# A change to a kernel

A Trainium2 kernel in raw Bass. Each change is traced through the code before it is run; then its result is given, and at the end why.

## The inputs

From the reference program:

~~~python
kernel_name = 'mk_adaln_d1_jaxref_r8_4039b0'
~~~

The reference program's inputs, by name, type and shape:

~~~text
L0_attn_x: float32 [8, 1024, 128]
L0_attn_qkv_w: float32 [128, 384]
L0_attn_qkv_b: float32 [384]
L0_attn_out_w: float32 [128, 128]
L0_attn_out_b: float32 [128]
L0_attn_proj: float32 [16, 8, 64]
L0_ffn_gate_w: float32 [8, 128]
L0_ffn_gate_b: float32 [8]
L0_ffn_expert_bias: float32 [8]
L0_ffn_w1: float32 [8, 128, 512]
L0_ffn_b1: float32 [8, 512]
L0_ffn_w2: float32 [8, 512, 128]
L0_ffn_b2: float32 [8, 128]
L0_c: float32 [8, 128]
L0_wmod: float32 [128, 768]
~~~

## The kernel

This version passes the check below. Parts that the changes do not touch are left out, as marked.

~~~python
from contextlib import ExitStack
import concourse.bass as bass
from concourse import mybir
P = 128
BATCH, SEQ, E = 8, 1024, 128
HEADS, HD, FEAT = 16, 8, 64
EXPERTS, DFF = 8, 512
CHUNKS = DFF // P
TOKENS = BATCH * SEQ
TILES = TOKENS // P
UNROLL = 4
GROUPS = TILES // UNROLL
PER_BATCH = SEQ // P
PAIRS = HEADS // 2
HW = HD + 1
WIN = 32
VH = 2 * HW
VW = HEADS * VH + 8
PARTS = 3
ROWS2 = 2 * HD
SLOT_A, SLOT_W = (0, 1, 2, 0, 1, 0), (0, 0, 0, 1, 1, 2)
STACK = len(SLOT_A) * ROWS2
SW = PAIRS * VH + 16
REGION = TOKENS + P
RW = 400
COL_X, COL_G, COL_ID = E, 2 * E, 3 * E
FTILES = TILES + EXPERTS
FUNROLL = 8
NOWHERE = 16384.0
EPS_LN, EPS_NORM = 1e-5, 1e-6
BIG = 3.0e38
# ... lines 32 to 35 left out
ALU = mybir.AluOpType
ACT = mybir.ActivationFunctionType
AX = mybir.AxisListType
def wait(eng, sem, value):
    if isinstance(value, int) and value <= 0:
        return
    eng.wait_ge(sem, value)
def adaln_block(nc, x, qkv_w, qkv_b, out_w, out_b, proj, gate_w, gate_b, expert_bias, w1, b1, w2, b2, c, wmod, out):
    ctx = ExitStack()
    with ctx:
        def sb(name, shape, dt=F32):
            return ctx.enter_context(nc.sbuf_tensor(name, shape, dt))
        def pb(name, shape):
            return ctx.enter_context(nc.psum_tensor(name, shape, F32))
        def sem(name):
            return ctx.enter_context(nc.semaphore(name))
        parts_dram = nc.dram_tensor("parts_dram", [2, PAIRS, PARTS, ROWS2, 2 * P], BF16).ap()
        dispatch = nc.dram_tensor("dispatch", [EXPERTS * REGION, RW], F32).ap()
# ... lines 54 to 63 left out
        before = sb("before", [P, EXPERTS, EXPERTS])
# ... lines 65 to 71 left out
        qb_col = sb("qb_col", [P, 1])
        kb_col = sb("kb_col", [P, 1])
        vb_row = sb("vb_row", [P, E])
        ob_row = sb("ob_row", [P, E])
        wo_sb = sb("wo_sb", [P, E])
        proj_st = sb("proj_st", [STACK, PAIRS, P], BF16)
        slot_of_part = sb("slot_of_part", [STACK, PARTS])
        gw_nat = sb("gw_nat", [EXPERTS, E])
        gwT = sb("gwT", [P, EXPERTS])
        gb_row = sb("gb_row", [P, EXPERTS])
        eb_row = sb("eb_row", [P, EXPERTS])
        gbias = sb("gbias", [P, EXPERTS])
        w1_sb = sb("w1_sb", [P, EXPERTS, DFF])
        w2_sb = sb("w2_sb", [P, EXPERTS, CHUNKS * E])
        b1_col = sb("b1_col", [P, CHUNKS, EXPERTS])
        b2_row = sb("b2_row", [P, EXPERTS, E])
        c_sb = sb("c_sb", [BATCH, E])
        c_tmp = sb("c_tmp", [BATCH, 3, E])
        cT = sb("cT", [P, BATCH])
        mod_rows = sb("mod_rows", [BATCH, 6, E])
        mod_bc = sb("mod_bc", [P, GROUPS, 3, E])
        saT = sb("saT", [P, BATCH, 2])
        caT = sb("caT", [P, BATCH, 2])
        wo_g = sb("wo_g", [P, GROUPS, E])
        ob_g = sb("ob_g", [P, GROUPS, E])
        x_in = [sb(f"x_in{k}", [P, E]) for k in range(4)]
        stats1, mv1, std1, xn1 = sb("stats1", [P, 6]), sb("mv1", [P, 2]), sb("std1", [P, 2]), sb("xn1", [P, 2, E])
        hT = sb("hT", [P, P])
# ... lines 100 to 103 left out
        kf = [sb(f"kf{k}", [P, HEADS * FEAT]) for k in range(2)]
# ... lines 105 to 126 left out
        n_f, n_i, n_s = sb("n_f", [P, EXPERTS]), sb("n_i", [P, EXPERTS], I32), sb("n_s", [P, EXPERTS], I32)
        n_t, t_begin, t_end, t_off = (sb(n, [P, EXPERTS]) for n in ("n_t", "t_begin", "t_end", "t_off"))
        ee = sb("ee", [P, EXPERTS, EXPERTS])
        sel_a, sel_b, sel = (kf_blk[:, :, :, :].rearrange("p j h t -> p (j h t)")[:, k * 640:k * 640 + FTILES * EXPERTS]
                             .rearrange("p (j e) -> p j e", e=EXPERTS) for k in range(3))
        valid, rows_f, exps_f, nowhere = (sb(n, [P, FTILES]) for n in ("valid", "rows_f", "exps_f", "nowhere"))
        rows_a, rows_b = sb("rows_a", [P, FTILES]), sb("rows_b", [P, FTILES])
        rows_i, exps_i = sb("rows_i", [P, FTILES], I32), sb("exps_i", [P, FTILES], I32)
        pad_at = sb("pad_at", [P, EXPERTS], U32)
        xt = [sb(f"xt{k}", [P, RW]) for k in range(4)]
        xt += [qfT[k // 2][:, :, :].rearrange("p j t -> p (j t)")[:, (k % 2) * RW:(k % 2 + 1) * RW] for k in range(FUNROLL - 4)]
        xtT = sb("xtT", [P, 2, P])
        w1_now = [kf[k][:, 0:DFF] for k in range(2)]
        hidT = [scoresT[:, CHUNKS * k:CHUNKS * k + CHUNKS, :] for k in range(2)]
        y1, y2 = sb("y1", [P, 2, E]), sb("y2", [P, 2, E])
        res = [kf_blk[:, k, 0, :] for k in range(FUNROLL)]
        res_i = [sb(f"res_i{k}", [P, 1], U32) for k in range(FUNROLL)]
        ring = pb("ring", [P, 4, 512])
        o_ps = pb("o_ps", [P, 512])
        f_ps = pb("f_ps", [P, 2, 512])
        m_ps = pb("m_ps", [P, 512])
        s = {n: sem(n) for n in (
            "waited", "weights_in", "proj_in", "split_act", "split_pool", "parts_out", "stack0", "stack1", "ffn_weights_in", "pool_consts", "dve_setup", "pe_setup", "act_setup", "pool_setup",
            "x_in0", "x_in1", "x_in2", "x_in3", "ln1_steps", "std1_done", "xT_ready", "hT_done", "qkv_ready",
            "qk_done", "v_done", "s_ready", "s_masked", "q_ready", "q_done", "k_ready", "k_lo_done", "k_hi_done",
# ... lines 152 to 161 left out
        stored = [s[f"out{k}"] for k in range(FUNROLL)]
        N_W, N_PROJ = 11, 2 * len(SLOT_A)
        N_FFN_LOADS = 2 + CHUNKS + EXPERTS
        SETUP_ZERO = 2
        SETUP_SILU, SETUP_CT, SETUP_ROWS = 45, 47, 59
        SETUP_DONE = SETUP_ROWS + 2 + 3 * BATCH
        PADS_KNOWN, TABLES_DONE = 1, 22
        x_t = x.rearrange("b (n p) e -> (b n) p e", p=P).rearrange("t p e -> (t p) e")
        out_rows = out.rearrange("b s e -> (b s) e")
        def steps(engine, body, first, last):
            lo, hi = 1, GROUPS - 1
            for n in range(first, lo * UNROLL):
                body(n, n // UNROLL, n % UNROLL, lambda k, n=n: 0 <= n + k < TILES)
            with engine.Fori(lo, hi) as i:
                for u in range(UNROLL):
                    body(i * UNROLL + u, i, u, lambda k: True)
            for n in range(hi * UNROLL, last + 1):
                body(n, n // UNROLL, n % UNROLL, lambda k, n=n: 0 <= n + k < TILES)
        def ffn_steps(engine, body):
            last = FTILES // FUNROLL - 1
            for m in range(-2, FUNROLL):
                body(m, m // FUNROLL, m % FUNROLL, lambda k, m=m: 0 <= m + k < FTILES)
            with engine.Fori(1, last) as i:
                for u in range(FUNROLL):
                    body(i * FUNROLL + u, i, u, lambda k: True)
            for m in range(last * FUNROLL, FTILES):
                body(m, m // FUNROLL, m % FUNROLL, lambda k, m=m: 0 <= m + k < FTILES)
        def y_ps(k):
            return o_ps[:, 0:E] if k == 0 else f_ps[:, 0, 0:E]
        def hid_ps(k, q):
            return ring[:, 2 * k + q // 2, (q % 2) * P:(q % 2 + 1) * P]
        def turn2(n, gr, u):
            return n // 2 + 1 if isinstance(n, int) else 2 * gr + u // 2 + 1
        def settled(eng):
            eng.sem_inc(s["waited"], 1)
        FIRST, LAST = -3, TILES + 2
        block = ctx.enter_context(nc.Block())
        @block.sync
        def _(sp):
            def load(dst, src, signal):
                sp.dma_start(dst, src).then_inc(s[signal], 16)
            load(c_sb[:, :], c, "weights_in")
            load(wmod_sb[:, :], wmod, "weights_in")
# ... lines 205 to 209 left out
            load(gb_row[:, :], gate_b[None, :].to_broadcast([P, EXPERTS]), "weights_in")
            load(eb_row[:, :], expert_bias[None, :].to_broadcast([P, EXPERTS]), "weights_in")
            with nc.allow_non_contiguous_dma(reason="bias columns"):
                load(qb_col[:, :], qkv_b[0:E][:, None], "weights_in")
                load(kb_col[:, :], qkv_b[E:2 * E][:, None], "weights_in")
            for t in range(4):
                sp.dma_start(x_in[t][:, :], x_t[t * P:(t + 1) * P, :]).then_inc(x_loaded[t], 16)
            sp.wait_ge(s["dve_setup"], SETUP_ZERO)
            for k in range(len(SLOT_A)):
                for h in range(2):
                    load(proj_f[k * ROWS2 + h * HD:k * ROWS2 + (h + 1) * HD, :, h * FEAT:(h + 1) * FEAT],
                         proj.rearrange("(j h) d m -> h d j m", h=2)[h], "proj_in")
            load(w1_sb[:, :, :], w1.rearrange("e d f -> d e f"), "ffn_weights_in")
            for e in range(EXPERTS):
                load(w2_sb[:, e, :].rearrange("p (c d) -> p c d", c=CHUNKS),
                     w2[e, :, :].rearrange("(c p) d -> p c d", p=P), "ffn_weights_in")
            with nc.allow_non_contiguous_dma(reason="bias columns"):
                for q in range(CHUNKS):
                    load(b1_col[:, q, :], b1[:, q * P:(q + 1) * P].rearrange("e p -> p e"), "ffn_weights_in")
            load(b2_row[:, :, :], b2.rearrange("e f -> (e f)")[None, :].to_broadcast([P, EXPERTS * E])
                 .rearrange("p (e f) -> p e f", e=EXPERTS), "ffn_weights_in")
            def step(n, gr, u, exists):
                t_now = n + 4
                if exists(4) and not (isinstance(n, int) and t_now < 4):
                    sp.wait_ge(s["ln1_steps"], 4 * n + 4)
                    settled(sp)
                    sp.wait_ge(s["xg_done"], n + 1)
                    settled(sp)
                    sp.dma_start(x_in[u][:, :], x_t[bass.ds(t_now * P, P), :]).then_inc(x_loaded[u], 16)
                if exists(2):
                    t, par = n + 2, u % 2
                    wait(sp, stacked[par], turn2(n, gr, u) * 48)
                    for k, (signal, value) in enumerate((("split_act", 2 * t + 1), ("split_act", 2 * t + 2), ("split_pool", 2 * t + 2))):
                        sp.wait_ge(s[signal], value)
                        if k == 0:
                            settled(sp)
                        sp.dma_start(parts_dram[par, :, k, :, :],
                                     parts[par][:, k, :, :].rearrange("p q t -> p (q t)")).then_inc(s["parts_out"], 16)
                    settled(sp)
                    sp.wait_ge(s["parts_out"], 48 * t + 48)
                    settled(sp)
                    wait(sp, s["kf_ready"], 2 * n + 2)
                    for rows, first in ((3, 0), (2, 3), (1, 5)):
                        sp.dma_start(stack[par][first * ROWS2:(first + rows) * ROWS2, :, :, :].rearrange("p j q t -> p j (q t)"),
                                     parts_dram[par, :, 0:rows, :, :].rearrange("j k r c -> (k r) j c")).then_inc(stacked[par], 16)
            steps(sp, step, FIRST, LAST)
            sp.wait_ge(s["table_steps"], TABLES_DONE)
            for k in range(4):
                sp.wait_ge(scattered[k], 16 * GROUPS)
            sp.wait_ge(s["pads_out"], 16 * EXPERTS)
            def load_rows(j, u):
                settled(sp)
                at = sp.value_load(rows_i[0:1, bass.ds(j, 1)], min_val=0, max_val=EXPERTS * REGION - P)
                sp.dma_start(xt[u][:, :], dispatch[bass.ds(at, P), :]).then_inc(xt_loaded[u], 16)
            for u in range(FUNROLL):
                load_rows(u, u)
            with sp.Fori(1, FTILES // FUNROLL) as i:
                for u in range(FUNROLL):
                    sp.wait_ge(s["res_done"], (i - 1) * FUNROLL + u + 1)
                    settled(sp)
                    load_rows(i * FUNROLL + u, u)
        @block.gpsimd
        def _(pool):
            g = nc.gpsimd
            g.memset(slot_of_part[:, :], 1.0).then_inc(s["pool_consts"], 1)
            g.memset(ident[:, :], 0.0).then_inc(s["pool_consts"], 1)
            g.memset(causal[:, :], 1.0).then_inc(s["pool_consts"], 1)
            g.memset(earlier[:, :], 1.0).then_inc(s["pool_consts"], 1)
            g.memset(batch_sel[:, :, :], 0.0).then_inc(s["pool_consts"], 1)
            g.memset(before[:, :, :], 1.0).then_inc(s["pool_consts"], 1)
            g.memset(ones[:, :], 1.0).then_inc(s["pool_consts"], 1)
            pool.wait_ge(s["pool_consts"], 7)
            for k, (first, end) in enumerate(((0, 48), (48, 80), (80, 96))):
                g.affine_select(out=slot_of_part[:, k:k + 1], in_=slot_of_part[:, k:k + 1], compare_op=ALU.is_ge, fill=0.0,
                                base=-first, pattern=[[0, 1]], channel_multiplier=1).then_inc(s["pool_consts"], 1)
                pool.wait_ge(s["pool_consts"], 8 + 2 * k)
                g.affine_select(out=slot_of_part[:, k:k + 1], in_=slot_of_part[:, k:k + 1], compare_op=ALU.is_gt, fill=0.0,
                                base=end, pattern=[[0, 1]], channel_multiplier=-1).then_inc(s["pool_consts"], 1)
# ... lines 288 to 295 left out
            g.affine_select(out=before[:, :, :], in_=before[:, :, :], compare_op=ALU.is_gt, fill=0.0, base=0,
                            pattern=[[1, EXPERTS], [-1, EXPERTS]], channel_multiplier=0).then_inc(s["pool_consts"], 1)
            g.iota(iota_i[:, 0:FTILES], pattern=[[1, FTILES]], base=0, channel_multiplier=0).then_inc(s["pool_consts"], 1)
            g.iota(iota_i[:, 80:88], pattern=[[-1, EXPERTS]], base=EXPERTS, channel_multiplier=0).then_inc(s["pool_consts"], 1)
            g.iota(iota_i[:, 88:96], pattern=[[REGION, EXPERTS]], base=0, channel_multiplier=0).then_inc(s["pool_consts"], 1)
            g.iota(iota_i[:, 96:97], pattern=[[1, 1]], base=0, channel_multiplier=1).then_inc(s["pool_consts"], 1)
            g.iota(iota_i[:, 128:128 + TILES], pattern=[[P, TILES]], base=0, channel_multiplier=1).then_inc(s["pool_consts"], 1)
            pool.wait_ge(s["dve_setup"], SETUP_DONE)
            def step(n, gr, u, exists):
                def grp(k):
                    return gr + (u + k) // 4
                if exists(1):
                    t, k = n + 1, (u + 1) % 4
                    pool.wait_ge(x_loaded[k], 16 * (grp(1) + 1))
                    wait(pool, s["ln2_steps"], 5 * (n - 3) + 1)
                    settled(pool)
                    g.tensor_tensor(xg[:, k, :], x_in[k][:, :], ob_g[:, grp(1), :], ALU.add).then_inc(s["xg_done"], 1)
                if exists(2):
                    t, par = n + 2, u % 2
                    wait(pool, s["split_pool"], 2 * t)
                    pool.wait_ge(s["split_act"], 2 * t + 1)
                    g.tensor_tensor(split_r[:, :, :], qkT[:, par, :, :], parts[par][:, 0, :, :],
                                    ALU.subtract).then_inc(s["split_pool"], 1)
                    pool.wait_ge(s["split_act"], 2 * t + 2)
                    g.tensor_tensor(parts[par][:, 2, :, :], split_r[:, :, :], parts[par][:, 1, :, :],
                                    ALU.subtract).then_inc(s["split_pool"], 1)
                if exists(-1):
                    t, k = n - 1, (u - 1) % 4
                    wait(pool, scattered[k], 16 * grp(-1))
                    settled(pool)
                    g.tensor_copy(stage[k][:, COL_G:COL_G + E], mod_bc[:, grp(-1), 2, :]).then_inc(s["payload_done"], 1)
                    g.tensor_copy(stage[k][:, COL_ID:COL_ID + 1], token_no[:, bass.ds(t, 1)]).then_inc(s["payload_done"], 1)
                    wait(pool, s["h_steps"], 2 * t)
                    pool.wait_ge(s["ln2_steps"], 5 * t + 5)
                    settled(pool)
                    g.tensor_tensor(h_tmp[:, :], xn2[:, :], mod_bc[:, grp(-1), 1, :], ALU.mult).then_inc(s["h_steps"], 1)
                    pool.wait_ge(s["h_steps"], 2 * t + 1)
                    settled(pool)
                    g.tensor_tensor(stage[k][:, 0:E], h_tmp[:, :], mod_bc[:, grp(-1), 0, :],
                                    ALU.add).then_inc(s["h_steps"], 1)
                if exists(-3):
                    t, k = n - 3, (u - 3) % 4
                    pool.wait_ge(s["rank_steps"], 4 * t + 4)
                    pool.wait_ge(s["h_steps"], 2 * t + 2)
                    pool.wait_ge(s["payload_done"], 2 * t + 2)
                    pool.wait_ge(s["ln2_steps"], 5 * t + 1)
                    settled(pool)
                    g.indirect_dma_start(out=dispatch[:, :], out_offset=bass.IndirectOffsetOnAxis(ap=slot_i[k][:, 0:1], axis=0),
                                         in_=stage[k][:, :], in_offset=None).then_inc(scattered[k], 16)
            steps(pool, step, FIRST, LAST)
            pool.wait_ge(s["table_steps"], PADS_KNOWN)
            for e in range(EXPERTS):
                g.indirect_dma_start(out=dispatch[:, :], out_offset=bass.IndirectOffsetOnAxis(ap=pad_at[:, e:e + 1], axis=0),
                                     in_=pad_rows[:, :], in_offset=None).then_inc(s["pads_out"], 16)
            def finish(j, u, i):
                wait(pool, stored[u], 16 * i)
                pool.wait_ge(s["y_steps"], 3 * j + 3)
                g.tensor_tensor(res[u][:, :], y2[:, u % 2, :], xt[u][:, COL_X:COL_X + E], ALU.add).then_inc(s["res_done"], 1)
                pool.wait_ge(s["res_done"], j + 1)
                settled(pool)
                g.indirect_dma_start(out=out_rows, out_offset=bass.IndirectOffsetOnAxis(ap=res_i[u][:, 0:1], axis=0),
                                     in_=res[u][:, :], in_offset=None, bounds_check=TOKENS - 1,
                                     oob_is_err=False).then_inc(stored[u], 16)
            for u in range(FUNROLL):
                finish(u, u, 0)
            with pool.Fori(1, FTILES // FUNROLL) as i:
                for u in range(FUNROLL):
                    finish(i * FUNROLL + u, u, i)
            for u in range(FUNROLL):
                pool.wait_ge(stored[u], 16 * (FTILES // FUNROLL))
        @block.scalar
        def _(act):
            a = nc.scalar
            act.wait_ge(s["weights_in"], 16 * N_W)
            a.activation(c_tmp[:, 0, :], c_sb[:, :], ACT.Exp, scale=-1.0).then_inc(s["act_setup"], 1)
            def step(n, gr, u, exists):
                def grp(k):
                    return gr + (u + k) // 4
                if exists(2):
# ... lines 375 to 379 left out
                    a.activation(hT[:, :], m_ps[:, 0:P], ACT.Identity, scale=caT_g(b2_),
                                 bias=saT_g(b2_)).then_inc(s["hT_done"], 1)
                    act.wait_ge(s["qkv_ready"], t + 1)
                    wait(act, s["split_pool"], 2 * n + 1)
                    a.activation(qkT[:, u % 2, 0, :], m_ps[:, 0:P], ACT.Identity, bias=qb_col[:, 0:1]).then_inc(s["qk_done"], 1)
                    a.activation(qkT[:, u % 2, 1, :], m_ps[:, P:2 * P], ACT.Identity, bias=kb_col[:, 0:1]).then_inc(s["qk_done"], 1)
                if exists(2):
                    t, par = n + 2, u % 2
                    wait(act, s["parts_out"], 48 * n + 48)
                    act.wait_ge(s["qk_done"], 2 * t + 2)
                    a.activation(parts[par][:, 0, :, :], qkT[:, par, :, :], ACT.Copy).then_inc(s["split_act"], 1)
                if exists(3):
                    act.wait_ge(s["ln1_steps"], 4 * (n + 3) + 2)
                    a.activation(std1[:, 0:1], mv1[:, 1:2], ACT.Sqrt, bias=eps_ln[:, 0:1]).then_inc(s["std1_done"], 1)
                if exists(2):
                    t, par = n + 2, u % 2
                    act.wait_ge(s["split_pool"], 2 * t + 1)
                    a.activation(parts[par][:, 1, :, :], split_r[:, :, :], ACT.Copy).then_inc(s["split_act"], 1)
                base = 2 * (u + 1)
                if exists(1):
                    t, par = n + 1, (u + 1) % 2
                    wait(act, s["o_ready"], n + 1 - 1)
                    for h in range(2):
                        act.wait_ge(s["q_ready"], 2 * t + h + 1)
                        a.activation(qfT[par][:, 4 * h:4 * h + 4, :],
                                     ring[:, (base + 4 + h) % 4, :].rearrange("p (j t) -> p j t", j=4),
                                     ACT.Relu).then_inc(s["q_done"], 1)
                if exists(-1):
                    act.wait_ge(s["onT_ready"], n)
                    wait(act, s["proj_ready"], n - 1)
                    a.activation(onT[:, :], m_ps[:, 0:P], ACT.Copy).then_inc(s["onT_done"], 1)
                if exists(1):
                    t = n + 1
                    wait(act, s["s_ready"], 4 * n + 4)
                    for h in range(2):
                        act.wait_ge(s["k_ready"], 2 * t + h + 1)
                        a.activation(kf_blk[0:FEAT, 4 * h:4 * h + 4, 0, :],
                                     ring[0:FEAT, (base + 6 + h) % 4, :].rearrange("p (j t) -> p j t", j=4),
                                     ACT.Relu).then_inc(s["k_lo_done"], 1)
                if exists(-2):
                    act.wait_ge(s["h2T_ready"], n - 1)
                    wait(act, s["gate_ready"], n - 2)
                    a.activation(h2T[:, :], m_ps[:, 0:P], ACT.Copy).then_inc(s["h2T_done"], 1)
                if exists(-1):
                    act.wait_ge(s["ln2_steps"], 5 * (n - 1) + 3)
                    a.activation(std2[:, 0:1], mv2[:, 1:2], ACT.Sqrt, bias=eps_ln[:, 0:1]).then_inc(s["std2_done"], 1)
                if exists(0):
                    act.wait_ge(s["o_ready"], n + 1)
                    wait(act, s["oT_ready"], n - 1)
                    a.activation(o_sb[u % 2][:, :], o_ps[:, 0:2 * P], ACT.Copy).then_inc(s["o_copied"], 1)
                    act.wait_ge(s["state_turned"], n + 1)
                    turned = f_ps[:, 1, 0:2 * P].rearrange("p (j c) -> p j c", c=WIN)
                    new = state[(u + 1) % 2][:, 0:PAIRS * VH].rearrange("p (j c) -> p j c", c=VH)
                    for h in range(2):
                        a.activation(new[FEAT * h:FEAT * h + FEAT, :, HW * h:HW * h + HW],
                                     turned[FEAT * h:FEAT * h + FEAT, :, VH * h:VH * h + HW],
                                     ACT.Copy).then_inc(s["state_done"], 1)
                if exists(1):
                    t, par = n + 1, (u + 1) % 2
                    wait(act, s["f_ready"], n + 1 - 1)
                    for h in range(2):
                        act.wait_ge(s["kf_ready"], 2 * t + h + 1)
                        a.activation(kf[par][:, 512 * h:512 * h + 512], ring[:, (base + 8 + h) % 4, :],
                                     ACT.Relu).then_inc(s["kf_done"], 1)
            def caT_g(i):
                return caT[:, :, :].rearrange("p b k -> p (b k)")[:, bass.ds(i, 1)]
            def saT_g(i):
                return saT[:, :, :].rearrange("p b k -> p (b k)")[:, bass.ds(i, 1)]
            act.wait_ge(s["dve_setup"], SETUP_DONE)
            steps(act, step, FIRST, LAST)
            def ffn(m, gr, u, exists):
                if exists(2):
                    act.wait_ge(s["xtT_ready"], m + 3)
                    wait(act, s["hid_ready"], m + 1)
                    a.activation(xtT[:, u % 2, :], m_ps[:, 0:P], ACT.Copy).then_inc(s["xtT_done"], 1)
                    e = act.value_load(exps_i[0:1, bass.ds(m + 2, 1)], min_val=0, max_val=EXPERTS - 1)
                    a.activation(w1_now[u % 2], w1_sb[:, e, :], ACT.Copy).then_inc(s["w1_set"], 1)
                if exists(1):
                    k = (u + 1) % 2
                    e = act.value_load(exps_i[0:1, bass.ds(m + 1, 1)], min_val=0, max_val=EXPERTS - 1)
                    act.wait_ge(s["hid_ready"], m + 2)
                    wait(act, s["y_ready"], m)
                    settled(act)
                    for q in range(CHUNKS // 2):
                        a.activation(hidT[k][:, q, :], hid_ps(k, q), ACT.Relu,
                                     bias=b1_col[:, q, bass.ds(e, 1)]).then_inc(s["hid_lo_done"], 1)
            act.wait_ge(s["table_steps"], TABLES_DONE)
            act.wait_ge(s["ffn_weights_in"], 16 * N_FFN_LOADS)
            ffn_steps(act, ffn)
        @block.vector
        def _(dve):
            v = nc.vector
            count = [0]
            def setup(ins, chained=True):
                count[0] += 1
                ins.then_inc(s["dve_setup"], 1)
                if chained:
                    dve.wait_ge(s["dve_setup"], count[0])
# ... lines 478 to 554 left out
            def step(n, gr, u, exists):
                def grp(k):
                    return gr + (u + k) // 4
                base = 2 * (u + 1)
                def mask(k):
                    dve.wait_ge(s["s_ready"], 4 * n + k + 1)
                    v.tensor_tensor(scoresT[:, 4 * k:4 * k + 4, :],
                                    ring[:, (base + k) % 4, :].rearrange("p (j t) -> p j t", j=4),
                                    causal[:, None, :].to_broadcast([P, 4, P]), ALU.mult).then_inc(s["s_masked"], 1)
                def high_keys(k):
                    dve.wait_ge(s["k_ready"], 2 * (n + 1) + k + 1)
                    v.tensor_scalar(kf_blk[FEAT:P, 4 * k:4 * k + 4, 1, :],
                                    ring[FEAT:P, (base + 6 + k) % 4, :].rearrange("p (j t) -> p j t", j=4),
                                    0.0, None, ALU.max).then_inc(s["k_hi_done"], 1)
# ... lines 569 to 661 left out
                if exists(-3):
                    t, k = n - 3, (u - 3) % 4
                    v.tensor_tensor_reduce(out=pos_m[:, :], in0=pos[:, :], in1=onehot[:, :], scale=1.0, scalar=0.0,
                                           op0=ALU.mult, op1=ALU.add, accum_out=slot[:, 0:1]).then_inc(s["rank_steps"], 1)
                if exists(-2):
                    t = n - 2
# ... lines 668 to 674 left out
                if exists(-2):
                    t = n - 2
                    dve.wait_ge(s["gate_steps"], 5 * t + 2)
                    v.scalar_tensor_tensor(out=score[:, :], in0=logits[:, :], scalar=top[:, 0:1], in1=expert_rank[:, :],
                                           op0=ALU.is_equal, op1=ALU.mult).then_inc(s["gate_steps"], 1)
                    dve.wait_ge(s["gate_steps"], 5 * t + 3)
                    v.reduce_max(best[:, :], score[:, :], AX.X).then_inc(s["gate_steps"], 1)
# ... lines 682 to 685 left out
            def table(ins):
                n_table[0] += 1
                ins.then_inc(s["table_steps"], 1)
                dve.wait_ge(s["table_steps"], n_table[0])
# ... lines 690 to 702 left out
            def over(a):
                return a[:, None, :].to_broadcast([P, FTILES, EXPERTS])
# ... lines 705 to 708 left out
            table(v.tensor_tensor(sel_a[:, :, :], sel[:, :, :], over(t_off[:, :]), ALU.mult))
            table(v.reduce_sum(rows_f[:, :], sel_a[:, :, :], AX.X))
            table(v.tensor_tensor(sel_b[:, :, :], sel[:, :, :], over(expert_no[:, :]), ALU.mult))
            table(v.reduce_sum(exps_f[:, :], sel_b[:, :, :], AX.X))
            table(v.scalar_tensor_tensor(out=rows_a[:, :], in0=tile_no[:, :], scalar=float(P), in1=valid[:, :],
                                         op0=ALU.mult, op1=ALU.mult))
            table(v.tensor_tensor(rows_b[:, :], rows_a[:, :], rows_f[:, :], ALU.add))
            table(v.tensor_copy(rows_i[:, :], rows_b[:, :]))
            table(v.tensor_copy(exps_i[:, :], exps_f[:, :]))
            table(v.tensor_scalar(nowhere[:, :], valid[:, :], -NOWHERE, NOWHERE, ALU.mult, ALU.add))
            assert n_table[0] == TABLES_DONE, n_table[0]
            def ffn(m, gr, u, exists):
                if exists(1):
                    e = dve.value_load(exps_i[0:1, bass.ds(m + 1, 1)], min_val=0, max_val=EXPERTS - 1)
                    k = (u + 1) % 2
                    dve.wait_ge(s["hid_ready"], m + 2)
                    wait(dve, s["y_ready"], m)
                    for q in range(CHUNKS // 2, CHUNKS):
                        v.tensor_scalar(hidT[k][:, q, :], hid_ps(k, q),
                                        b1_col[:, q, bass.ds(e, 1)], 0.0, ALU.add, ALU.max).then_inc(s["hid_hi_done"], 1)
                if exists(0):
                    k = u % 2
                    e = dve.value_load(exps_i[0:1, bass.ds(m, 1)], min_val=0, max_val=EXPERTS - 1)
                    wait(dve, stored[u], 16 * gr)
                    v.tensor_scalar(res_i[u][:, :], xt[u][:, COL_ID:COL_ID + 1], nowhere[:, bass.ds(m, 1)], None,
                                    ALU.add).then_inc(s["res_i_done"], 1)
                    dve.wait_ge(s["y_ready"], m + 1)
                    wait(dve, s["res_done"], m - 1)
                    v.tensor_tensor(y1[:, k, :], y_ps(k), b2_row[:, e, :], ALU.add).then_inc(s["y_steps"], 1)
                    dve.wait_ge(s["y_steps"], 3 * m + 1)
                    dve.wait_ge(s["res_i_done"], m + 1)
                    v.tensor_tensor(y2[:, k, :], y1[:, k, :], xt[u][:, COL_G:COL_G + E], ALU.mult).then_inc(s["y_steps"], 2)
            dve.wait_ge(s["ffn_weights_in"], 16 * N_FFN_LOADS)
            ffn_steps(dve, ffn)
        @block.tensor
        def _(pe):
            mm = nc.tensor.matmul
            def tp(dst, src, n_part=P):
                return nc.tensor.transpose(dst, src, ident[0:n_part, 0:n_part])
            pe.wait_ge(s["pool_consts"], 23)
            pe.wait_ge(s["dve_setup"], SETUP_SILU)
            tp(m_ps[:, 0:BATCH], c_sb[:, :], BATCH).then_inc(s["pe_setup"], 1)
            tp(m_ps[:, 8:8 + EXPERTS], gw_nat[:, :], EXPERTS).then_inc(s["pe_setup"], 1)
            pe.wait_ge(s["dve_setup"], SETUP_CT)
            for k in range(2):
                mm(ring[0:BATCH, k, 0:384], cT[:, :], wmod_sb[:, 384 * k:384 * k + 384], start=True, stop=True).then_inc(s["pe_setup"], 1)
            pe.wait_ge(s["dve_setup"], SETUP_ROWS)
            tp(m_ps[:, 16:24], mod_rows[:, 4, :], BATCH)
            tp(m_ps[:, 24:32], mod_rows[:, 5, :], BATCH).then_inc(s["pe_setup"], 1)
            for b in range(BATCH):
                if b >= 4:
                    pe.wait_ge(s["dve_setup"], SETUP_ROWS + 2 + 3 * (b - 3))
                mm(ring[:, b % 4, :], batch_sel[:, b, :], mod_rows[:, 0:4, :], start=True, stop=True).then_inc(s["pe_setup"], 1)
            pe.wait_ge(s["dve_setup"], SETUP_DONE)
            USES = [("xT", 2, [("hT_done", 1, 1)]),
# ... lines 764 to 770 left out
            def small_bank_free(use, n, exists):
                at = [name for name, _, _ in USES].index(use)
                back = 0
                while True:
# ... lines 775 to 780 left out
                    if exists(off - back):
# ... lines 782 to 785 left out
                        return
            def step(n, gr, u, exists):
                def grp(k):
                    return gr + (u + k) // 4
                base = 2 * (u + 1)
                def scores(k, first=0, end=4):
                    if k >= 2:
                        pe.wait_ge(s["kf_done"], 2 * n + k - 1)
                    for h in range(4 * k + first, 4 * k + end):
                        last = mm(ring[:, (base + k) % 4, P * (h % 4):P * (h % 4) + P], kf_blk[:, h // 2, h % 2, :],
                                  qfT[u % 2][:, h // 2, :], start=True, stop=True)
                    if end == 4:
                        last.then_inc(s["s_ready"], 1)
# ... lines 799 to 826 left out
                def features(signal, k, pos, src):
                    for j in range(4 * k, 4 * k + 4):
                        last = mm(ring[:, (base + pos) % 4, P * (j % 4):P * (j % 4) + P], proj_st[:, j, :],
                                  stack[(u + 1) % 2][:, j, src, :], start=True, stop=True)
                    last.then_inc(s[signal], 1)
# ... lines 832 to 846 left out
                def key_features(k):
                    wait(pe, s["s_masked"], 4 * n + k + 3)
                    features("k_ready", k, 6 + k, 1)
# ... lines 850 to 856 left out
                    def dst(j):
                        return o_ps[WIN * (j % 4):WIN * (j % 4) + WIN, G * P:(G + 1) * P]
# ... lines 859 to 872 left out
                if exists(-1):
                    pe.wait_ge(s["onT_done"], n)
                    mm(m_ps[:, P:2 * P], onT[:, :], wo_g[:, grp(-1), :], start=True, stop=True).then_inc(s["proj_ready"], 1)
                if exists(0):
                    sums(1).then_inc(s["o_ready"], 1)
# ... lines 878 to 881 left out
                if exists(0):
                    pe.wait_ge(s["state_steps"], 5 * gr + u + (2 if u == 3 else 1))
                    wait(pe, s["state_done"], 2 * n)
                    for k in range(2):
                        last = tp(f_ps[:, 1, k * P:(k + 1) * P], state_sum[:, k, :])
                    last.then_inc(s["state_turned"], 1)
                if exists(1):
                    t = n + 1
                    for k in range(2):
                        pe.wait_ge(s["q_done"], 2 * t + k + 1)
                        for j in range(4 * k, 4 * k + 4):
                            last = mm(ring[:, (base + 8 + k) % 4, P * (j % 4):P * (j % 4) + P], stack[(u + 1) % 2][:, j, 1, :],
                                      proj_st[:, j, :], start=True, stop=True)
                        last.then_inc(s["kf_ready"], 1)
                if exists(-3):
                    if exists(-2):
# ... lines 898 to 901 left out
                    mm(m_ps[:, 400:408], earlier[:, :], onehot[:, :], start=True, stop=True)
                    mm(m_ps[:, 408:416], ones[:, :], onehot[:, :], start=True, stop=True).then_inc(s["rank_ready"], 1)
                if exists(-2):
                    pe.wait_ge(s["h2T_done"], n - 1)
                    mm(m_ps[:, 384:392], h2T[:, :], gwT[:, :], start=True, stop=True).then_inc(s["gate_ready"], 1)
            steps(pe, step, FIRST, LAST)
            def ffn(m, gr, u, exists):
                if exists(2):
                    wait(pe, s["xtT_done"], m + 2)
                    pe.wait_ge(xt_loaded[(u + 2) % FUNROLL], 16 * (gr + (u + 2) // FUNROLL + 1))
                    tp(m_ps[:, 0:P], xt[(u + 2) % FUNROLL][:, 0:E]).then_inc(s["xtT_ready"], 1)
                if exists(1):
                    pe.wait_ge(s["xtT_done"], m + 2)
                    pe.wait_ge(s["w1_set"], m + 2)
                    wait(pe, s["hid_lo_done"], CHUNKS // 2 * m)
                    wait(pe, s["hid_hi_done"], CHUNKS // 2 * m)
                    for q in range(CHUNKS):
                        last = mm(hid_ps((u + 1) % 2, q), w1_now[(u + 1) % 2][:, q * P:(q + 1) * P], xtT[:, (u + 1) % 2, :],
                                  start=True, stop=True)
                    last.then_inc(s["hid_ready"], 1)
                if exists(0):
                    e = pe.value_load(exps_i[0:1, bass.ds(m, 1)], min_val=0, max_val=EXPERTS - 1)
                    pe.wait_ge(s["hid_lo_done"], CHUNKS // 2 * (m + 1))
                    pe.wait_ge(s["hid_hi_done"], CHUNKS // 2 * (m + 1))
                    wait(pe, s["y_steps"], 3 * (m - 2) + 1)
                    for q in range(CHUNKS):
                        last = mm(y_ps(u % 2), hidT[u % 2][:, q, :], w2_sb[:, e, q * E:(q + 1) * E],
                                  start=(q == 0), stop=(q == CHUNKS - 1))
                    last.then_inc(s["y_ready"], 1)
            pe.wait_ge(s["table_steps"], TABLES_DONE)
            pe.wait_ge(s["ffn_weights_in"], 16 * N_FFN_LOADS)
            ffn_steps(pe, ffn)
_INS = ["L0_attn_x", "L0_attn_qkv_w", "L0_attn_qkv_b", "L0_attn_out_w", "L0_attn_out_b", "L0_attn_proj",
        "L0_ffn_gate_w", "L0_ffn_gate_b", "L0_ffn_expert_bias", "L0_ffn_w1", "L0_ffn_b1", "L0_ffn_w2", "L0_ffn_b2",
        "L0_c", "L0_wmod"]
_OUT = ((BATCH, SEQ, E), "float32")
def kernel(**inputs):
# ... lines 939 to 943 left out
    for name in _INS:
        a = _np.ascontiguousarray(inputs[name])
        arrays[f"in_{name}"] = a
        args.append(nc.dram_tensor(f"in_{name}", a.shape, mybir.dt.from_np(a.dtype), kind="ExternalInput").ap())
    shape, dtype = _OUT
    args.append(nc.dram_tensor("out_x", shape, mybir.dt.from_np(_np.dtype(dtype)), kind="ExternalOutput").ap())
# ... lines 950 to 953 left out
~~~

## The check

Each version is built for the chip and then run in the instruction-level simulator with its race detector on. The run must end, and the outputs must be finite and agree with the reference within bounds. A version can fail by a data race, a semaphore race, a deadlock, NaN or inf, wrong values, a read of memory that it has not written, or a refusal by the build. The simulator fills memory that was never written with NaN and refuses most reads of bytes that still belong to an earlier tile.

## Change 1, to the kernel above

~~~diff
--- before.py
+++ after.py
@@ -6,6 +6,8 @@
 HEADS, HD, FEAT = 16, 8, 64
 EXPERTS, DFF = 8, 512
 CHUNKS = DFF // P
+COL_B1, COL_B2 = DFF, DFF + CHUNKS
+WW = COL_B2 + E
 TOKENS = BATCH * SEQ
 TILES = TOKENS // P
 UNROLL = 4
@@ -81,10 +83,8 @@
         gb_row = sb("gb_row", [P, EXPERTS])
         eb_row = sb("eb_row", [P, EXPERTS])
         gbias = sb("gbias", [P, EXPERTS])
-        w1_sb = sb("w1_sb", [P, EXPERTS, DFF])
+        w1_sb = sb("w1_sb", [P, EXPERTS, WW])
         w2_sb = sb("w2_sb", [P, EXPERTS, CHUNKS * E])
-        b1_col = sb("b1_col", [P, CHUNKS, EXPERTS])
-        b2_row = sb("b2_row", [P, EXPERTS, E])
         c_sb = sb("c_sb", [BATCH, E])
         c_tmp = sb("c_tmp", [BATCH, 3, E])
         cT = sb("cT", [P, BATCH])
@@ -136,7 +136,7 @@
         xt = [sb(f"xt{k}", [P, RW]) for k in range(4)]
         xt += [qfT[k // 2][:, :, :].rearrange("p j t -> p (j t)")[:, (k % 2) * RW:(k % 2 + 1) * RW] for k in range(FUNROLL - 4)]
         xtT = sb("xtT", [P, 2, P])
-        w1_now = [kf[k][:, 0:DFF] for k in range(2)]
+        w1_now = [kf[k][:, 0:WW] for k in range(2)] + [sb(f"w1_now{k}", [P, WW])[:, :] for k in range(2)]
         hidT = [scoresT[:, CHUNKS * k:CHUNKS * k + CHUNKS, :] for k in range(2)]
         y1, y2 = sb("y1", [P, 2, E]), sb("y2", [P, 2, E])
         res = [kf_blk[:, k, 0, :] for k in range(FUNROLL)]
@@ -184,7 +184,7 @@
             with engine.Fori(1, last) as i:
                 for u in range(FUNROLL):
                     body(i * FUNROLL + u, i, u, lambda k: True)
-            for m in range(last * FUNROLL, FTILES):
+            for m in range(last * FUNROLL, FTILES + 1):
                 body(m, m // FUNROLL, m % FUNROLL, lambda k, m=m: 0 <= m + k < FTILES)
         def y_ps(k):
             return o_ps[:, 0:E] if k == 0 else f_ps[:, 0, 0:E]
@@ -219,14 +219,14 @@
                 for h in range(2):
                     load(proj_f[k * ROWS2 + h * HD:k * ROWS2 + (h + 1) * HD, :, h * FEAT:(h + 1) * FEAT],
                          proj.rearrange("(j h) d m -> h d j m", h=2)[h], "proj_in")
-            load(w1_sb[:, :, :], w1.rearrange("e d f -> d e f"), "ffn_weights_in")
+            load(w1_sb[:, :, 0:DFF], w1.rearrange("e d f -> d e f"), "ffn_weights_in")
             for e in range(EXPERTS):
                 load(w2_sb[:, e, :].rearrange("p (c d) -> p c d", c=CHUNKS),
                      w2[e, :, :].rearrange("(c p) d -> p c d", p=P), "ffn_weights_in")
             with nc.allow_non_contiguous_dma(reason="bias columns"):
                 for q in range(CHUNKS):
-                    load(b1_col[:, q, :], b1[:, q * P:(q + 1) * P].rearrange("e p -> p e"), "ffn_weights_in")
-            load(b2_row[:, :, :], b2.rearrange("e f -> (e f)")[None, :].to_broadcast([P, EXPERTS * E])
+                    load(w1_sb[:, :, COL_B1 + q], b1[:, q * P:(q + 1) * P].rearrange("e p -> p e"), "ffn_weights_in")
+            load(w1_sb[:, :, COL_B2:WW], b2.rearrange("e f -> (e f)")[None, :].to_broadcast([P, EXPERTS * E])
                  .rearrange("p (e f) -> p e f", e=EXPERTS), "ffn_weights_in")
             def step(n, gr, u, exists):
                 t_now = n + 4
@@ -352,6 +352,7 @@
                 pool.wait_ge(s["y_steps"], 3 * j + 3)
                 g.tensor_tensor(res[u][:, :], y2[:, u % 2, :], xt[u][:, COL_X:COL_X + E], ALU.add).then_inc(s["res_done"], 1)
                 pool.wait_ge(s["res_done"], j + 1)
+                pool.wait_ge(s["res_i_done"], j + 1)
                 settled(pool)
                 g.indirect_dma_start(out=out_rows, out_offset=bass.IndirectOffsetOnAxis(ap=res_i[u][:, 0:1], axis=0),
                                      in_=res[u][:, :], in_offset=None, bounds_check=TOKENS - 1,
@@ -449,20 +450,21 @@
             steps(act, step, FIRST, LAST)
             def ffn(m, gr, u, exists):
                 if exists(2):
+                    e = act.value_load(exps_i[0:1, bass.ds(m + 2, 1)], min_val=0, max_val=EXPERTS - 1)
+                if exists(1):
+                    k = (u + 1) % 2
+                    act.wait_ge(s["hid_ready"], m + 2)
+                    wait(act, s["y_ready"], m)
+                    for q in range(CHUNKS // 2):
+                        a.activation(hidT[k][:, q, :], hid_ps(k, q), ACT.Relu,
+                                     bias=w1_now[(u + 1) % 4][:, COL_B1 + q:COL_B1 + q + 1]).then_inc(s["hid_lo_done"], 1)
+                if exists(2):
                     act.wait_ge(s["xtT_ready"], m + 3)
                     wait(act, s["hid_ready"], m + 1)
                     a.activation(xtT[:, u % 2, :], m_ps[:, 0:P], ACT.Copy).then_inc(s["xtT_done"], 1)
-                    e = act.value_load(exps_i[0:1, bass.ds(m + 2, 1)], min_val=0, max_val=EXPERTS - 1)
-                    a.activation(w1_now[u % 2], w1_sb[:, e, :], ACT.Copy).then_inc(s["w1_set"], 1)
-                if exists(1):
-                    k = (u + 1) % 2
-                    e = act.value_load(exps_i[0:1, bass.ds(m + 1, 1)], min_val=0, max_val=EXPERTS - 1)
-                    act.wait_ge(s["hid_ready"], m + 2)
-                    wait(act, s["y_ready"], m)
+                    wait(act, s["y_steps"], 3 * (m - 2) + 1)
                     settled(act)
-                    for q in range(CHUNKS // 2):
-                        a.activation(hidT[k][:, q, :], hid_ps(k, q), ACT.Relu,
-                                     bias=b1_col[:, q, bass.ds(e, 1)]).then_inc(s["hid_lo_done"], 1)
+                    a.activation(w1_now[(u + 2) % 4], w1_sb[:, e, :], ACT.Copy).then_inc(s["w1_set"], 1)
             act.wait_ge(s["table_steps"], TABLES_DONE)
             act.wait_ge(s["ffn_weights_in"], 16 * N_FFN_LOADS)
             ffn_steps(act, ffn)
@@ -718,26 +720,29 @@
             table(v.tensor_scalar(nowhere[:, :], valid[:, :], -NOWHERE, NOWHERE, ALU.mult, ALU.add))
             assert n_table[0] == TABLES_DONE, n_table[0]
             def ffn(m, gr, u, exists):
-                if exists(1):
-                    e = dve.value_load(exps_i[0:1, bass.ds(m + 1, 1)], min_val=0, max_val=EXPERTS - 1)
-                    k = (u + 1) % 2
+                j, slot_ = m - 1, (u - 1) % FUNROLL
+                def relu(q):
                     dve.wait_ge(s["hid_ready"], m + 2)
+                    dve.wait_ge(s["w1_set"], m + 2)
                     wait(dve, s["y_ready"], m)
-                    for q in range(CHUNKS // 2, CHUNKS):
-                        v.tensor_scalar(hidT[k][:, q, :], hid_ps(k, q),
-                                        b1_col[:, q, bass.ds(e, 1)], 0.0, ALU.add, ALU.max).then_inc(s["hid_hi_done"], 1)
-                if exists(0):
-                    k = u % 2
-                    e = dve.value_load(exps_i[0:1, bass.ds(m, 1)], min_val=0, max_val=EXPERTS - 1)
-                    wait(dve, stored[u], 16 * gr)
-                    v.tensor_scalar(res_i[u][:, :], xt[u][:, COL_ID:COL_ID + 1], nowhere[:, bass.ds(m, 1)], None,
+                    v.tensor_scalar(hidT[(u + 1) % 2][:, q, :], hid_ps((u + 1) % 2, q),
+                                    w1_now[(u + 1) % 4][:, COL_B1 + q:COL_B1 + q + 1], 0.0,
+                                    ALU.add, ALU.max).then_inc(s["hid_hi_done"], 1)
+                if exists(-1):
+                    dve.wait_ge(s["y_ready"], j + 1)
+                    wait(dve, s["res_done"], j - 1)
+                    v.tensor_tensor(y1[:, slot_ % 2, :], y_ps(slot_ % 2), w1_now[slot_ % 4][:, COL_B2:WW], ALU.add).then_inc(s["y_steps"], 1)
+                if exists(1):
+                    relu(2)
+                if exists(-1):
+                    dve.wait_ge(s["y_steps"], 3 * j + 1)
+                    v.tensor_tensor(y2[:, slot_ % 2, :], y1[:, slot_ % 2, :], xt[slot_][:, COL_G:COL_G + E], ALU.mult).then_inc(s["y_steps"], 2)
+                if exists(1):
+                    relu(3)
+                if exists(-1):
+                    wait(dve, stored[slot_], 16 * (gr + (u - 1) // FUNROLL))
+                    v.tensor_scalar(res_i[slot_][:, :], xt[slot_][:, COL_ID:COL_ID + 1], nowhere[:, bass.ds(j, 1)], None,
                                     ALU.add).then_inc(s["res_i_done"], 1)
-                    dve.wait_ge(s["y_ready"], m + 1)
-                    wait(dve, s["res_done"], m - 1)
-                    v.tensor_tensor(y1[:, k, :], y_ps(k), b2_row[:, e, :], ALU.add).then_inc(s["y_steps"], 1)
-                    dve.wait_ge(s["y_steps"], 3 * m + 1)
-                    dve.wait_ge(s["res_i_done"], m + 1)
-                    v.tensor_tensor(y2[:, k, :], y1[:, k, :], xt[u][:, COL_G:COL_G + E], ALU.mult).then_inc(s["y_steps"], 2)
             dve.wait_ge(s["ffn_weights_in"], 16 * N_FFN_LOADS)
             ffn_steps(dve, ffn)
         @block.tensor
~~~

### Trace

1. Hunks in order.
 - Constants: COL_B1 = 512, COL_B2 = 516, WW = 644.
 - Buffers: `w1_sb` becomes [P, 8, 644]; `b1_col` and `b2_row` go.
 - `w1_now` becomes four entries: two views of `kf`, two new tensors.
 - `ffn_steps`: the tail runs to m = 72.
 - SP loads: w1, b1 and b2 all go into `w1_sb`, on `ffn_weights_in`.
 - Pool `finish`: adds a wait on `res_i_done` after the `res_done` wait.
 - ACT `ffn`: relu of tile m+1 first, then xtT copy, a wait on `y_steps`, then the copy into `w1_now[(u + 2) % 4]`.
 - DVE `ffn`: y1, y2 and res_i move to tile j = m-1, interleaved with two relus; biases come from `w1_now`; y2 loses its wait on `res_i_done`.
 - PE: no hunk.

2. Space and loads. `w1_sb` takes 8*644*4 = 20608 bytes per partition. The removed set was 16384 + 128 + 4096 = 20608, so that part is neutral. The two new tensors add 5152 bytes; the total cannot be formed from the printed lines. The load count stays 1 + 8 + 4 + 1 = 14 = `2 + CHUNKS + EXPERTS`, and the destinations are disjoint columns. `kf` is 1024 wide, so 0:644 fits.

3. Does the longer tail disturb other engines? FTILES = 72 and `last` = 8. The loops give m = -2..7, 8..63 and now 64..72. At m = 72 only `exists(-1)` holds (71). ACT and PE test 2, 1 and 0, all false. DVE therefore handles j = 0..71 exactly once. The index `(gr + (u - 1) // FUNROLL)` at m = 8 gives slot 7 and count 16*0, right for tile 7; at m = 72 it gives slot 7 and 16*8, right for tile 71.

4. Does ACT's new order deadlock? At m = -2 ACT copies xtT and weights of tile 0. At m = -1 it waits `hid_ready` >= 1; PE at m = -1 transposes tile 1 (`xtT_done` >= 1) and runs tile 0 (`w1_set` >= 1), so it is met. In mid-loop, m = 20: ACT needs `hid_ready` >= 22, which PE gives in its step 20 from `w1_set` >= 22 and `xtT_done` >= 22, both from ACT step 19. ACT then needs `y_steps` >= 55, which is y1 of tile 18, in DVE step 19, needing `y_ready` >= 19. PE's y of tile 18 precedes its step 20. DVE step 20 relu needs `hid_ready` >= 22 and `y_ready` >= 20, both available. Pool's new wait for tile j needs DVE step j+1, whose relu is of tile j+2; loads of that tile need only `res_done` >= j-5. No cycle appears.

5. Is a `w1_now` slot overwritten too early? ACT writes tile m+2 over tile m-2 in the four-slot ring. The wait `wait(act, s["y_steps"], 3 * (m - 2) + 1)` marks y1 of tile m-2, the last bias reader. y1 itself followed `y_ready` of tile m-2, which required both relu halves of that tile. Bias reads before the write are excluded by `hid_ready` >= m+2 on ACT and the explicit `w1_set` wait on DVE. The four-slot scheme holds for ACT and DVE. The first use over the `kf` views follows `xtT_ready`, raised by PE after its attention matmuls, and matmuls complete in program order.

6. Which slot does PE read? Its line is unchanged: `mm(hid_ps((u + 1) % 2, q), w1_now[(u + 1) % 2][:, q * P:(q + 1) * P], ...)`. For tile 0 slot 0 and tile 1 slot 1, both match. For tile 2, ACT writes w1_now[2], but PE reads w1_now[0], which holds tile 0's weights. For tile 3 it reads slot 1, tile 1's. Tile 4 matches again. So tiles with index mod 4 of 2 or 3 use the expert of two tiles earlier. Where the expert changes between j-2 and j, the first matmul uses another expert's weights while b1, w2 and b2 are the right expert's. With 8 experts laid out over 72 tiles, some such boundaries land there on nearly any routing: finite but wrong.

7. Does that misread also race? ACT writes slot 0 with tile 4 at m = 2, after `hid_ready` >= 4, so PE has finished tiles 0 to 3. PE reads tile 4 after `w1_set` >= 5. Both sides are ordered; this place yields wrong numbers only.

8. What did y2's removed wait protect? Formerly `dve.wait_ge(s["res_i_done"], m + 1)` stood before y2. Its chain ran res_i, y2, `y_steps` 3m+3, Pool's add, `res_done`, then SP's reload of xt. res_i reads `xt[slot_][:, COL_ID:COL_ID + 1]`, column 384, inside the 400 columns that SP rewrites. Now DVE step m = 1 issues y1(0), relu(2), y2(0), relu(3), res_i(0).

9. Is the new chain closed elsewhere? Pool's add for tile 0 waits only `y_steps` >= 3, raised by y2(0), and increments `res_done` to 1. The new `pool.wait_ge(s["res_i_done"], j + 1)` comes after that increment, so it guards only the indirect DMA's read of `res_i`. SP waits `s["res_done"], (i - 1) * FUNROLL + u + 1` = 1 at i = 1, u = 0, calls `settled`, and starts `sp.dma_start(xt[u][:, :], dispatch[...])` for tile 8. Neither `res_done` nor anything SP waits on follows res_i(0). DVE may still be held at relu(3) or at res_i. The DMA write of xt[0] and the DVE read of xt[0] column 384 are unordered. The same holds for each later tile reloaded, j up to 63. The Trainium skill's overview says engines run in parallel and synchronize only through semaphores, so being usually early gives no order.

10. Remaining places. y1 over y1 of j-2: the `res_done` wait j-1 covers Pool's tile j-2, hence y2 of it. y_ps reuse: PE waits `y_steps` 3*(m-2)+1. `y_steps` rises in one DVE order, 1 then 2, as its waits expect. In the ring, ACT reads bank 2k and DVE bank 2k+1, so they do not collide. `res_i` rewrite waits `stored[slot_]`.

11. Weighing. Two faults stand: the unordered xt reload against the res_i read, present from tile 0 / tile 8 on every run as a missing order, and PE's stale weight slot, seen only when outputs are compared. The race detector acts during the run, ahead of the comparison. The forecast is a data race on `xt`; wrong values are the second possibility.

Verdict before the run: it fails with a data race (chance of passing: 2 in 100).

### Result

The version failed with a data race.

~~~text
RaceCondition: Single-core race (core 0)
WRITE(xt0) without proper synchronization with prior op READ(xt0) which is DVE instruction #2052, but this WRITE is only synchronized with DVE instructions through #2050. The current op is SDMA packets on HWDGE queue of SP (qSPDynamicHW) engines 0,1,2,3,4,5,6,7,8,9,10,11,12,13,14,15 (#493 on engine 0).
Prior Instruction I-4194 : DVE TensorScalarPtr out=[dt.uint32@res_i0_set:[[1, 128], [1, 1]]] in=[dt.float32@xt0_set+384:[[400, 128], [1, 1]], dt.float32@nowhere_set:[[72, 128], [1, 1]]] op0=AluOpType.add reverse0=False op1=AluOpType.bypass reverse1=False apply_transpose=False is_tensor_scalar_addr=False is_scalar_tensor_tensor=False is_tensor_tensor_scan=False negate_second_output=False  update:S[res_i_done]++1
Current Instruction I-590 :  SP DMACopy out=[dt.float32@xt0_set:[[400, 128], [1, 400]], R64[SP_bcreg0_lo:SP_bcreg0_hi]] in=[dt.float32@dispatch_set:R[SP_tmp_588][[400, 128], [1, 400]], R64[SP_bcreg0_lo:SP_bcreg0_hi]] queue=qSPDynamicHW mode=Copy oob_is_err=True cce_op=AluOpType.bypass single_packet=False ant_dge_precooked=True  update:S[xt0]+=16
~~~

## Trying a fix

Step 9 found this race: DVE #2052 is `res_i(0)`, reading `xt0` at column 384, while SP's reload is ordered only through #2050, `y2(0)`. `res_done` must therefore follow `res_i_done`. Step 6's slip, PE's `% 2` slot of `w1_now`, is mended too.

~~~diff
--- before.py
+++ after.py
@@ -351,7 +351,7 @@
                 wait(pool, stored[u], 16 * i)
                 pool.wait_ge(s["y_steps"], 3 * j + 3)
+                pool.wait_ge(s["res_i_done"], j + 1)
                 g.tensor_tensor(res[u][:, :], y2[:, u % 2, :], xt[u][:, COL_X:COL_X + E], ALU.add).then_inc(s["res_done"], 1)
                 pool.wait_ge(s["res_done"], j + 1)
-                pool.wait_ge(s["res_i_done"], j + 1)
                 settled(pool)
                 g.indirect_dma_start(out=out_rows, out_offset=bass.IndirectOffsetOnAxis(ap=res_i[u][:, 0:1], axis=0),
@@ -922,5 +922,5 @@
                     wait(pe, s["hid_hi_done"], CHUNKS // 2 * m)
                     for q in range(CHUNKS):
-                        last = mm(hid_ps((u + 1) % 2, q), w1_now[(u + 1) % 2][:, q * P:(q + 1) * P], xtT[:, (u + 1) % 2, :],
+                        last = mm(hid_ps((u + 1) % 2, q), w1_now[(u + 1) % 4][:, q * P:(q + 1) * P], xtT[:, (u + 1) % 2, :],
                                   start=True, stop=True)
                     last.then_inc(s["hid_ready"], 1)
~~~

Pool's add, and so `res_done` and SP's reload, now follows `res_i(j)`. DVE step j+1 reaches it needing only `res_done` of j-1, so no cycle forms. PE reads slot (m+1) mod 4, the one ACT filled; its next overwrite comes after `hid_ready` and y1. No count or space changes. The remaining risk is an order in the rearranged loop that the early stop hid. Chance of passing: 90 in 100.

The patched version passed the check.

The run confirms that the patch cures the race; no chip ran it. The `% 4` hunk was never tested alone. The forecast's "needing only `res_done` of j-1" is false: DVE also waits for `y_ready`, `hid_ready`, `w1_set` and `stored[slot_]`. None of these needs Pool's add of tile j, so there is still no cycle. Pool's add can no longer overlap relu(3) and `res_i`. A wait on `res_i_done` in SP before `load_rows` in its loop would leave that overlap.

## Why change 1 failed

In the passing kernel `res_i`, with its `dve.wait_ge(s["res_i_done"], m + 1)`, stood before y2, so `res_done` implied that the column had been read. The deciding rule comes from the code and the message: an increment that SP's wait needs has to come after the read, directly or through other engines' waits.

For the second fault, the reader of a ring has to name the slot that the writer filled for the same tile.

The Trainium skill's architecture overview says that engines synchronize only through semaphores, so on a chip the reload could replace the token number first and send rows to wrong places; not run.

The trace in hindsight. The forecast was right. Steps 8 and 9 decided it: `res_i` now issued behind y2, and SP's reload behind `res_done` alone. They named the buffer, the column and both engines that the message prints.

Step 6's "nearly any routing" is a guess about the inputs, and step 11's order of the two faults rested on how the checker runs.

The result settles that the detector objects to the reload. The second fault, PE reading `w1_now[(u + 1) % 2]` while ACT fills four slots, is real in the code, but its effect was not run.

To carry over. When a read of a reloaded buffer is moved behind the instruction whose semaphore frees that buffer, check that the reload still comes after the moved read, either by a wait of the reloading engine or by a wait in front of the freeing increment; a wait placed on another engine after the freeing increment does not cover it.
